# A change to a kernel

A Trainium2 kernel in raw Bass. Each change is traced through the code before it is run; then its result is given, and at the end why.

## The inputs

From the reference program:

~~~python
kernel_name = 'mk_decoder_preln_d2_seqx_r4_d52c7d'
~~~

The reference program's inputs, by name, type and shape:

~~~text
x: float32 [2, 1024, 256]
ctx_1024: float32 [2, 64, 256]
L0_attn_Wq: float32 [256, 1024]
L0_attn_Wkv: float32 [256, 2048]
L0_attn_Wo: float32 [1024, 256]
L0_attn_bo: float32 [256]
L0_attn_rel_emb: float32 [32, 16]
L0_xattn_Wq: float32 [256, 512]
L0_xattn_Wk: float32 [256, 512]
L0_xattn_Wv: float32 [256, 512]
L0_xattn_Wo: float32 [512, 256]
L0_xattn_bo: float32 [256]
L0_ffn_norm_weight: float32 [256]
L0_ffn_gate_weight: bfloat16 [8, 256]
L0_ffn_gate_bias: bfloat16 [8]
L0_ffn_mlp1_weight: bfloat16 [8, 512, 256]
L0_ffn_mlp1_bias: bfloat16 [8, 512]
L0_ffn_mlp2_weight: bfloat16 [8, 256, 256]
L0_ffn_mlp2_bias: bfloat16 [8, 256]
L1_attn_la_wqs: float32 [16, 256, 64]
L1_attn_la_wks: float32 [16, 256, 64]
L1_attn_la_wvs: float32 [16, 256, 64]
L1_attn_la_pw: float32 [1024, 256]
L1_attn_la_pb: float32 [256]
L1_attn_la_g: float32 [256]
L1_attn_la_b: float32 [256]
L1_attn_lf_w1: float32 [256, 1024]
L1_attn_lf_b1: float32 [1024]
L1_attn_lf_w2: float32 [1024, 256]
L1_attn_lf_b2: float32 [256]
L1_attn_lf_g: float32 [256]
L1_attn_lf_b: float32 [256]
L1_attn_sa_wqs: float32 [16, 256, 64]
L1_attn_sa_wks: float32 [16, 256, 64]
L1_attn_sa_wvs: float32 [16, 256, 64]
L1_attn_sa_pw: float32 [1024, 256]
L1_attn_sa_pb: float32 [256]
L1_attn_sa_g: float32 [256]
L1_attn_sa_b: float32 [256]
L1_attn_pf_w1: float32 [256, 1024]
L1_attn_pf_b1: float32 [1024]
L1_attn_pf_w2: float32 [1024, 256]
L1_attn_pf_b2: float32 [256]
L1_attn_pf_g: float32 [256]
L1_attn_pf_b: float32 [256]
L1_xattn_W_qa: float32 [8, 256, 256]
L1_xattn_b_qa: float32 [8, 256]
L1_xattn_W_ka: float32 [8, 256, 256]
L1_xattn_b_ka: float32 [8, 256]
L1_xattn_W_va: float32 [8, 256, 256]
L1_xattn_b_va: float32 [8, 256]
L1_xattn_W_qt: float32 [8, 256, 256]
L1_xattn_b_qt: float32 [8, 256]
L1_xattn_W_kt: float32 [8, 256, 256]
L1_xattn_b_kt: float32 [8, 256]
L1_xattn_W_vt: float32 [8, 256, 256]
L1_xattn_b_vt: float32 [8, 256]
L1_xattn_W_o: float32 [8, 256, 256]
L1_xattn_b_o: float32 [8, 256]
L1_xattn_W_ffn: float32 [8, 256, 256]
L1_xattn_b_ffn: float32 [8, 256]
L1_xattn_gamma: float32 [8, 256]
L1_xattn_beta: float32 [8, 256]
L1_xattn_gating_factor: float32 [8]
L1_ffn_Wg: float32 [256, 8]
L1_ffn_A: float32 [8, 256, 16]
L1_ffn_B: float32 [8, 16, 256]
~~~

## The kernel

This version passes the check below. Parts that the changes do not touch are left out, as marked.

~~~python
import math
from contextlib import ExitStack
import numpy as np
import concourse.bass as bass
from concourse import mybir
F32 = mybir.dt.float32
F32R = mybir.dt.float32r
BF16 = mybir.dt.bfloat16
ALU = mybir.AluOpType
ACT = mybir.ActivationFunctionType
AX = mybir.AxisListType
P = 128
D = 256
KC = D // P
B, T = 2, 1024
N = B * T
CH = 512
NT = CH // P
NCH = N // CH
PT = 2
CP = PT * P
NP = N // CP
BP = T // CP
EPS = 1e-5
H0, DH = 16, 64
HP = H0 // 2
NKEY = 64
XH, WIN = 8, 4
WK = NKEY // WIN
E0, I0 = 8, 256
LIMIT, ALPHA = 7.0, 1.702
SEG = 32
FF = 1024
EH, EHD = 8, 32
R = 16
BUCKETS = 32
STRIP = T + T - P
HUGE = 3.0e38
class Signals:
    def __init__(self, nc, phase):
        self.nc, self.phase, self.made, self.ctx = nc, phase, {}, ExitStack()
    def __call__(self, name):
        if name not in self.made:
            self.made[name] = self.ctx.enter_context(self.nc.semaphore(f"{self.phase}_{name}"))
        return self.made[name]
    def reserve(self, names):
        for name in names.split():
            self(name)
    def zero(self, g):
        for s in self.made.values():
            g.sem_clear(s)
    def free(self):
        self.ctx.close()
class Banks:
    def __init__(self, sig, banks, units):
        self.sig, self.banks, self.units = sig, banks, units
        self.at = {u: i for i, u in enumerate(units)}
    def __call__(self, stage, n):
        return self.banks[self.at[stage, n] % len(self.banks)]
    def take(self, pe, stage, n):
        i = self.at[stage, n]
        if i >= len(self.banks):
            holder, m = self.units[i - len(self.banks)]
            pe.wait_ge(self.sig(f"{holder}_out"), m + 1)
        return self(stage, n)
class Turns:
    def __init__(self, psum):
        self.psum, self.count, self.unit, self.holder, self.taken = psum, 0, {}, {}, {}
    def add(self, sig, units, banks):
        for stage, n in units:
# ... lines 71 to 78 left out
    def __init__(self, turns, sig):
        self.turns, self.sig = turns, sig
    def __call__(self, stage, n):
        return self.turns.psum[:, self.turns.unit[self.sig.phase, stage, n][0], :]
    def take(self, pe, stage, n):
        held = self.turns.unit[self.sig.phase, stage, n][1]
        if held:
            sig, holder, m = held
            pe.wait_ge(sig(f"{holder}_out"), m + 1)
        return self(stage, n)
class Chain:
    def __init__(self, eng, sem):
        self.eng, self.sem, self.n = eng, sem, 0
    def __call__(self, instruction):
        instruction.then_inc(self.sem, 1)
        self.n += 1
        self.eng.wait_ge(self.sem, self.n)
def spread(ap, n):
    return ap.unsqueeze(2).broadcast_to([ap.shape[0], ap.shape[1], n])
def over_tiles(ap, n):
    return ap.unsqueeze(1).broadcast_to([ap.shape[0], n, ap.shape[1]])
def norm_buffers(sb, name, tiles=PT):
    return sb(f"{name}_st", [P, tiles, 6]), sb(f"{name}_mv", [P, tiles, 2]), sb(f"{name}_rs", [P, tiles])
def norm_stats(v, sig, ln, s, x, buffers):
    st, mv, _ = buffers
    tiles = st.shape[1]
    if s:
        v.wait_ge(sig(f"{ln}_eps"), s)
        v.wait_ge(sig(f"{ln}_h"), tiles * s)
    for t in range(tiles):
        v.bn_stats(st[:, t, :], x[:, t, :]).then_inc(sig(f"{ln}_stats"), 1)
    for t in range(tiles):
        v.wait_ge(sig(f"{ln}_stats"), tiles * s + t + 1)
        v.bn_aggr(mv[:, t, :], st[:, t, :]).then_inc(sig(f"{ln}_var"), 1)
def norm_rstd(g, sig, ln, s, buffers, mhalf):
    _, mv, rs = buffers
    tiles = rs.shape[1]
    g.wait_ge(sig(f"{ln}_var"), tiles * (s + 1))
    if s:
        g.wait_ge(sig(f"{ln}_h"), tiles * s)
    g.tensor_scalar(rs[:, :], mv[:, :, 1], EPS, None, ALU.add).then_inc(sig(f"{ln}_eps"), 1)
    g.wait_ge(sig(f"{ln}_eps"), s + 1)
    g.tensor_tensor(rs[:, :], rs[:, :], mhalf[:, 0:tiles], ALU.pow).then_inc(sig(f"{ln}_rstd"), 1)
def norm_apply(v, sig, ln, s, x, out, buffers):
    _, mv, rs = buffers
    v.wait_ge(sig(f"{ln}_rstd"), s + 1)
    for t in range(rs.shape[1]):
        v.tensor_scalar(out[:, t, :], x[:, t, :], mv[:, t, 0:1], rs[:, t:t + 1],
                        ALU.subtract, ALU.mult).then_inc(sig(f"{ln}_h"), 1)
def halves(bank):
    return bank.rearrange("p (m n) -> p m n", m=2)
def tiles_of(bank):
    return bank.rearrange("p (t d) -> p t d", t=PT)
def part_columns(pe, sig, banks, stage, n, rows, ident, dt=F32):
    bank = banks.take(pe, stage, n)
    if dt != F32:
        bank = bank.bitcast(dt)
    for k in range(KC):
        for t in range(PT):
            last = pe.transpose(bank[:, (k * PT + t) * P:(k * PT + t + 1) * P], rows[:, t, k * P:(k + 1) * P], ident[:, :])
    last.then_inc(sig(f"{stage}_ps"), 1)
def part_projected(pe, sig, banks, stage, s, weight, cols, count):
    for u in range(count // 2):
        bank = banks.take(pe, stage, s * (count // 2) + u)
# ... lines 143 to 148 left out
def part_rows(pe, sig, banks, stage, n, cols, weight, pieces, width=D):
    bank = banks.take(pe, stage, n)
    for t in range(PT):
        for k in range(pieces):
            last = pe.matmul(bank[:, t * D:t * D + width], cols[:, k, t * P:(t + 1) * P], weight[:, k, :],
                             start=k == 0, stop=k == pieces - 1)
    last.then_inc(sig(f"{stage}_ps"), 1)
def passes(pieces):
    return [(wp, cp, k) for wp, cp in ((0, 0), (1, 0), (0, 1)) for k in range(pieces)]
def split_projected(pe, sig, banks, stage, s, weight, cols, count, parts=None):
    terms = passes(KC)
    for u in parts or range(count // 2):
        bank = banks.take(pe, stage, s * (count // 2) + u)
        for i in range(2):
            m = 2 * u + i
            for n, (wp, cp, k) in enumerate(terms):
                last = pe.matmul(bank[:, i * CP:(i + 1) * CP], weight[:, wp, k, m * P:(m + 1) * P], cols[:, cp, k, :],
                                 start=n == 0, stop=n == len(terms) - 1)
        last.then_inc(sig(f"{stage}_ps"), 1)
def split_rows(pe, sig, banks, stage, n, cols, weight, pieces):
    terms = passes(pieces)
    bank = banks.take(pe, stage, n)
# ... lines 171 to 187 left out
def top_two_weights(v, sig, name, chain, rev, w, combine, s, made=False):
# ... lines 189 to 194 left out
    first, second = (w["e1"][:, :], w["e"][:, :]) if made else (c[:, 1, :], c[:, 2, :])
# ... lines 196 to 216 left out
def prepare(nc, A, S, K, psum, hT, raw, W):
    ident, identb, mhalf = K["ident"], K["identb"], K["mhalf"]
    with ExitStack() as ctx:
        sig = Signals(nc, "s")
        def sb(name, shape, dt=F32):
            return ctx.enter_context(nc.sbuf_tensor(f"s_{name}", shape, dt))
# ... lines 223 to 232 left out
        gate = sb("gate", [P, 1])
# ... lines 234 to 236 left out
        units = [(c, k) for c in range(NCH) for k in range(KC)]
        empty = [(1, "table_out", 4), (2, "table_out", 4), (3, "table_out", 4), (4, "kb_out", 2),
                 (5, "bv_out", 1), (6, "ek_out", 4), (7, "ek_out", 8), (0, "ev_out", 1)]
        with nc.Block() as block:
# ... lines 241 to 351 left out
            def _(v):
# ... lines 353 to 362 left out
                v.tensor_copy(vrow[:, :], psum[:, 5, :]).then_inc(sig("bv_out"), 1)
# ... lines 364 to 386 left out
                for u, (c, k) in enumerate(units):
                    v.wait_ge(sig("hT_hi"), u + 1)
                    cols = slice(c * CH, (c + 1) * CH)
                    v.tensor_tensor(hT[1][:, k, cols], psum[:, empty[u][0], :], hT[0][:, k, cols].bitcast(F32), ALU.subtract)
        return [sig]
def self_attention(nc, A, S, K, psum, early):
    ident = K["ident"]
    with ExitStack() as ctx:
        def sb(name, shape, dt=F32, lies=None):
            if lies is not None:
                move_on(nc, ctx, f"a_{name}", lies)
            return ctx.enter_context(nc.sbuf_tensor(f"a_{name}", shape, dt))
        hT = [sb("hT_hi", [P, KC, N], F32R), sb("hT_lo", [P, KC, N], F32R)]
        raws = [sb(f"raw{r}", [P, KC, 3 * P]) for r in range(2)]
        Ws = [sb(f"W{r}", [P, 2, KC, 3 * P], F32R, lies=32) for r in range(2)]
# ... lines 402 to 410 stand in the diff
        pT = sb("pT", [P, 2, 2, KT, GQ])
        o = sb("o", [P, 2, GQ])
        blocks = [(pair, b) for pair in range(HP) for b in range(B)]
        tiles = [(pair, b, qt) for pair, b in blocks for qt in range(KT)]
        NI, NG = len(tiles), len(tiles) // 2
        parts = [("k", 0), ("k", 1), ("q", 0), ("q", 1)] + [("v", c) for c in range(KT // 2)]
        NU = len(parts)
        ACT_V = NU - 4
        units = [(pair, b, what, c) for pair, b in blocks for what, c in parts]
        bank_p, bank_o = psum[:, 7, :], psum[:, 6, :]
        def unit_bank(u):
            return psum[:, u, :] if u < NU else bank_p
        def scores_banks(hl):
            return psum[:, 2 * hl:2 * hl + 2, :]
        def probs(st, j):
            n, hl = st // 2, st % 2
# ... lines 427 to 432 stand in the diff
                def load_strips(pair):
                    for hl in range(2):
                        row = S["table"][pair * 2 + hl:pair * 2 + hl + 1, :]
                        sp.dma_start(strip[:, pair % 2, hl, :],
                                     bass.AP(row.tensor, row.offset, [[1, P], [1, STRIP]])).then_inc(sig(f"ld_strip{pair % 2}"), 16)
# ... lines 438 to 461 left out
            def _(pe):
# ... lines 463 to 478 left out
                def transposed(n, hl):
                    st = 2 * n + hl
                    pe.wait_ge(sig("scaled"), st + 1)
                    for j, emptied in enumerate(("pT_act", "pT_dve")):
                        if st:
                            pe.wait_ge(sig(emptied), st)
                        for k in range(4):
                            kt = 4 * j + k
                            last = pe.transpose(psum[:, 4 + j, k * P:(k + 1) * P], sm[:, st % RING, kt * P:(kt + 1) * P], ident[:, :])
                        last.then_inc(sig("p_ps"), 1)
# ... lines 489 to 503 left out
                def project(u):
# ... lines 505 to 516 left out
                    else:
                        for t in range(2):
# ... lines 519 to 522 left out
                            for k in range(KC):
                                last = pe.matmul(bank[:, t * 2 * P:t * 2 * P + P], hT[1][:, k, tile], W[:, 0, k, 2 * P:3 * P],
                                                 start=False, stop=k == KC - 1)
                    last.then_inc(sig("proj_ps"), 1)
                for u in range(NU):
                    project(u)
                scores(0)
                for n in range(NI):
# ... lines 531 to 541 stand in the diff
            def _(a):
                def exps(st):
                    a.wait_ge(sig("biased"), st + 1)
                    at = st % SUMS
                    if st >= SUMS:
                        a.wait_ge(sig("scaled"), st - SUMS + 1)
                    a.activation(sm[:, st % RING, :], sm[:, st % RING, :], ACT.Exp, scale=-1.0,
                                 bias=mn[:, at:at + 1], accum_out=rsum[:, at:at + 1]).then_inc(sig("exps"), 1)
                def emptied(st):
                    a.wait_ge(sig("p_ps"), 2 * st + 1)
                    a.activation(probs(st, 0), psum[:, 4, :].rearrange("p (k q) -> p k q", k=4), ACT.Copy).then_inc(sig("pT_act"), 1)
# ... lines 553 to 557 left out
                def project(u):
                    _, b, what, c = units[u]
                    bank = unit_bank(u)
                    a.wait_ge(sig("proj_ps"), u + 1)
                    if what == "k":
                        if u % NU == 0 and u >= 2 * NU:
                            a.wait_ge(sig("scores"), 2 * KT * (u // NU - 1))
                        last = a.activation(KH[:, b, c * CH:(c + 1) * CH], bank, ACT.Copy)
                    elif what == "q":
                        last = a.activation(QH[:, b, (1 - c) * CH:(2 - c) * CH], bank[:, ::-1], ACT.Copy, scale=-DH ** -0.5)
                    else:
                        if u % NU == ACT_V and u >= 2 * NU:
                            a.wait_ge(sig("o_ps"), KT // 2 * (u // NU - 1))
                        last = a.activation(V[:, b, 2 * c:2 * c + 2, :], bank.rearrange("p (t s n) -> p t s n", t=2, s=2)[:, :, 0, :], ACT.Copy)
                    last.then_inc(sig("proj_hi"), 1)
                def split(pair):
# ... lines 574 to 576 left out
                    a.activation(Ws[pair % 2][:, 0, :, :], raws[pair % 2][:, :, :], ACT.Copy).then_inc(sig("w_hi"), 1)
# ... lines 578 to 581 left out
                for n in range(NI):
# ... lines 583 to 585 left out
                    if n + 1 < NI:
                        exps(2 * n + 2)
                    emptied(2 * n + 1)
                    if n + 1 < NI:
# ... lines 590 to 599 stand in the diff
                    at = st % SUMS
                    g.wait_ge(sig("inverse"), st + 1)
                    g.tensor_tensor(sm[:, st % RING, :], sm[:, st % RING, :], rsum[:, at:at + 1].broadcast_to([P, T]),
# ... lines 603 to 608 stand in the diff
            @block.vector
            def _(v):
                def biased(st):
# ... lines 612 to 618 left out
                    at = st % SUMS
                    v.tensor_tensor_reduce(out=sm[:, st % RING, :], in0=scores_banks(hl).rearrange("p c n -> p (c n)"),
                                           in1=strip[:, pair % 2, hl, qt * P:qt * P + T],
                                           scale=1.0, scalar=HUGE, op0=ALU.add, op1=ALU.min,
# ... lines 623 to 626 left out
                def inverted(st):
                    v.wait_ge(sig("exps"), st + 1)
                    at = st % SUMS
                    v.reciprocal(rsum[:, at:at + 1], rsum[:, at:at + 1]).then_inc(sig("inverse"), 1)
                def project(u):
                    _, b, what, c = units[u]
                    bank = unit_bank(u)
                    v.wait_ge(sig("proj_hi"), u + 1)
                    if what == "k":
                        tok = slice(c * CH, (c + 1) * CH)
                        last = v.tensor_tensor(KL[:, b, tok], bank, KH[:, b, tok].bitcast(F32), ALU.subtract)
                    elif what == "q":
                        tok = slice((1 - c) * CH, (2 - c) * CH)
                        last = v.scalar_tensor_tensor(QL[:, b, tok], bank[:, ::-1], -DH ** -0.5, QH[:, b, tok].bitcast(F32),
                                                      ALU.mult, ALU.subtract)
                    else:
                        rows = V[:, b, 2 * c:2 * c + 2, :]
                        last = v.tensor_tensor(rows, rows, bank.rearrange("p (t s n) -> p t s n", t=2, s=2)[:, :, 1, :], ALU.add)
                    last.then_inc(sig("proj_out"), 1)
                def split(pair):
                    v.wait_ge(sig("w_hi"), pair)
                    v.tensor_tensor(Ws[pair % 2][:, 1, :, :], raws[pair % 2][:, :, :], Ws[pair % 2][:, 0, :, :].bitcast(F32),
                                    ALU.subtract).then_inc(sig("w_lo"), 1)
                for u in range(NU):
                    project(u)
                biased(0)
                biased(1)
# ... lines 654 to 670 stand in the diff
def load_rows(sp, have, s, rows):
    for dst, src in rows:
# ... lines 673 to 676 left out
def mixture_rows(A, S, slots, s):
# ... lines 678 to 684 left out
def past_to(at, lies):
    return at + (lies - at) % LINE
def move_on(nc, ctx, name, lies):
    skip = (lies - nc.sbuf_base) % LINE
    if skip:
        ctx.enter_context(nc.sbuf_tensor(f"{name}_lies", [P, skip // 4], F32))
def mixture_slot(nc, ctx, r):
    return [ctx.enter_context(nc.sbuf_tensor(f"b_{name}_in{r}", shape, F32))
            for name, shape in (("oT", [P, HP, CP]), ("x", [P, PT, D]), ("kb", [P, 4 * 2 * WK]), ("vb", [P, 512]))]
def mixture_early(nc, ctx, A, S):
    def sb(name, shape, dt=F32):
        return ctx.enter_context(nc.sbuf_tensor(f"b_{name}", shape, dt))
    early = {"have": Signals(nc, "bw"), "nw": sb("nw", [P, D]), "gw": sb("gw", [P, KC, E0], BF16), "gb": sb("gb", [P, E0], BF16),
# ... lines 698 to 717 stand in the diff
        return ctx.enter_context(nc.sbuf_tensor(f"b_{name}", shape, dt))
    wo, bwq, bwo, bo_a, bo_b, nw, gw, gb = (early[n] for n in ("wo", "bwq", "bwo", "bo_a", "bo_b", "nw", "gw", "gb"))
    w2b = sb("w2b", [P, E0, KC, D], BF16)
    where = {"attended": early["wo_at"], "raw": early["bwq_at"], "crossed": nc.sbuf_base}
# ... lines 722 to 728 stand in the diff
    G = PT * XH
    pr, pT = sb("pr", [P, G, WK]), sb("pT", [P, CP])
    where["mixed"] = nc.sbuf_base
    w1 = sb("w1", [P, KC, E0 * 2 * I0], BF16)
    w2 = sb("w2", [P, E0, KC, D], F32R, lies=96)
    b1b, b1 = sb("b1b", [P, E0, 2, KC], BF16), sb("b1", [P, E0, KC])
    NB, ONE = E0 * KC, 32
# ... lines 736 to 739 left out
    bn, mn = norm_buffers(sb, "bn"), norm_buffers(sb, "mn")
    mx = sb("mx", [P, G])
# ... lines 742 to 754 left out
    def order(s):
        every = [("up", s - 2, 0), ("up", s - 2, 1), ("up", s - 2, 2), ("ay", s, 0), ("mb", s - 2, 0),
# ... lines 757 to 761 left out
        if s == NP:
            every = [("up", s - 2, 0), ("up", s - 2, 1), ("up", s - 2, 2), ("next", 0, "columns"), ("mb", s - 2, 0),
# ... lines 764 to 767 left out
        if s == NP + 1:
            every = [("up", s - 2, n) for n in range(4)] + [("mb", s - 2, 0)]
            for n in range(4):
                every += [("down", s - 2, n), ("up", s - 2, n + 4)]
                if n in (0, 2):
# ... lines 773 to 778 stand in the diff
    following = Signals(nc, "g")
    units = []
    for s in every_step:
        for stage, p, n in order(s):
            if stage == "next":
                units += [(following, "dT" if n == "columns" else "d" + n[0], 0 if n == "columns" else int(n[1]))]
            elif stage == "up":
# ... lines 786 to 794 left out
    for signals, stage, n in units:
        turns.add(signals, [(stage, n)], range(8))
    banks = turns.of(sig)
# ... lines 798 to 839 left out
    def tensor(pe, then):
# ... lines 841 to 907 left out
        def up(s, e):
# ... lines 909 to 911 left out
            for part, stage in enumerate(("ug", "ul")):
                bank = banks.take(pe, stage, s * E0 + e)
                for m in range(KC):
                    at = e * 2 * I0 + part * I0 + m * P
# ... lines 916 to 932 left out
        for s in every_step:
            for stage, p, n in order(s):
# ... lines 935 to 940 left out
                elif stage[0] == "m":
# ... lines 942 to 944 left out
            if s == 0:
                pe.wait_ge(sig("wide"), 1)
# ... lines 947 to 955 stand in the diff
            if n >= ER:
                a.wait_ge(sig("m_act"), n - ER + 1)
            for m in range(KC):
                last = a.activation(gs[:, n % ER, m, :], banks("ug", n)[:, m * CP:(m + 1) * CP],
                                    ACT.Gelu_apprx_sigmoid, bias=b1[:, e, m:m + 1])
            last.then_inc(sig("ug_out"), 1)
        def high(s, e):
# ... lines 963 to 966 left out
            a.activation(act_hi[:, e % 2, :, :], act[:, e % 2, :, :], ACT.Copy).then_inc(sig("m_hi"), 1)
        def first_sums(q):
            if q:
                a.wait_ge(sig("m_out"), q)
# ... lines 971 to 977 stand in the diff
                    gated(q, e)
                high(q, 0)
# ... lines 980 to 1015 left out
            if front:
                for u in range(2):
                    a.wait_ge(sig("bq_ps"), 2 * s + u + 1)
                    a.activation(qT[:, 2 * u:2 * u + 2, :], halves(banks("bq", 2 * s + u)), ACT.Copy,
                                 scale=DH ** -0.5).then_inc(sig("bq_out"), 1)
# ... lines 1021 to 1052 left out
            if front:
                for u in range(2):
                    a.wait_ge(sig("bv_ps"), 2 * s + u + 1)
                    a.activation(bo[:, 0, 2 * u:2 * u + 2, :], halves(banks("bv", 2 * s + u)), ACT.Copy).then_inc(sig("bv_hi"), 1)
# ... lines 1057 to 1061 left out
    def gpsimd(g, then):
        def low(s, e):
            n = s * E0 + e
            g.wait_ge(sig("m_hi"), n + 1)
            g.tensor_tensor(act_lo[:, e % 2, :, :], act[:, e % 2, :, :], act_hi[:, e % 2, :, :].bitcast(F32),
                            ALU.subtract).then_inc(sig("m_lo"), 1)
# ... lines 1068 to 1077 stand in the diff
            if middle:
                g.wait_ge(sig("m_ss"), PT * s)
                g.tensor_scalar(ss[:, :], ss[:, :], 1.0 / D, EPS, ALU.mult, ALU.add).then_inc(sig("m_ms"), 1)
                g.wait_ge(sig("m_ms"), s)
                g.tensor_tensor(ss[:, :], ss[:, :], mhalf[:, 0:PT], ALU.pow).then_inc(sig("m_rms"), 1)
# ... lines 1083 to 1091 left out
                g.tensor_tensor(x1[:, :, :], x1[:, :, :], over_tiles(bo_b[:, :], PT), ALU.add).then_inc(sig("x1_bo"), 1)
# ... lines 1093 to 1098 left out
                g.tensor_tensor(pr[:, :, :], pr[:, :, :], spread(mx[:, :], WK), ALU.mult).then_inc(sig("b_probs"), 1)
# ... lines 1100 to 1109 left out
                g.tensor_tensor(x3[:, q % 2, :, :], x2[:, q % XR, :, :], mo[:, :, :], ALU.add).then_inc(sig("x3"), 1)
            if s == 0:
                for signals in old:
# ... lines 1113 to 1122 stand in the diff
                v.wait_ge(sig("bq_ps"), 2 * s)
            v.tensor_tensor(hT[:, 1, :, :], halves(banks("bT", s)), hT[:, 0, :, :].bitcast(F32),
                            ALU.subtract).then_inc(sig("bT_out"), 1)
        def low_outputs(s):
            for u in range(2):
                v.wait_ge(sig("bv_hi"), 2 * s + u + 1)
                if s:
                    v.wait_ge(sig("by_ps"), s)
                v.tensor_tensor(bo[:, 1, 2 * u:2 * u + 2, :], halves(banks("bv", 2 * s + u)),
                                bo[:, 0, 2 * u:2 * u + 2, :].bitcast(F32), ALU.subtract).then_inc(sig("bv_out"), 1)
# ... lines 1133 to 1147 left out
        def weighted(s, e):
# ... lines 1149 to 1151 left out
            for t in range(PT):
                last = v.scalar_tensor_tensor(acc[:, t, :], banks("m2", n)[:, t * D:(t + 1) * D],
                                              comb[:, s % 2, t, e:e + 1], acc[:, t, :], ALU.mult, ALU.add)
            last.then_inc(sig("m2_out"), 1)
        def summed(s):
            v.wait_ge(sig("m2_out"), E0 * (s + 1))
            chain(v.tensor_copy(accb[:, :, :], acc[:, :, :]))
            if s:
                v.wait_ge(sig("x3"), s)
# ... lines 1161 to 1167 stand in the diff
                v.wait_ge(sig("br_ps"), 1)
                v.tensor_copy(b1r[0:NB, :], banks("br", 0)[0:NB, 0:P]).then_inc(sig("br_out"), 1)
# ... lines 1170 to 1225 left out
                v.tensor_tensor(x1[:, :, :], tiles_of(banks("ay", s)), slots[s % 2][1][:, :, :], ALU.add).then_inc(sig("ay_out"), 1)
                v.wait_ge(sig("ay_out"), s + 1)
                norm_stats(v, sig, "bn", s, x1, bn)
            if middle:
# ... lines 1230 to 1232 left out
                for t in range(PT):
                    v.scalar_tensor_tensor(nr[:, t, :], normed[:, t, :], ss[:, t:t + 1], nw[:, :],
                                           ALU.mult, ALU.mult).then_inc(sig("m_normed"), 1)
# ... lines 1236 to 1239 left out
                clipped(q, 3)
            if front:
# ... lines 1242 to 1253 stand in the diff
                    low_columns(s)
                weighted(q, 1)
                clipped(q, 4)
            if middle:
                v.wait_ge(sig("mg_ps"), s)
                v.tensor_tensor(lg[:, :, :], banks("mg", p)[:, 0:PT * E0].rearrange("p (t e) -> p t e", t=PT),
                                over_tiles(gb[:, :], PT), ALU.add).then_inc(sig("mg_out"), 1)
# ... lines 1261 to 1267 left out
            if front:
                v.wait_ge(sig("bs_ps"), s + 1)
                sc = banks("bs", s)[:, 0:G * WK].rearrange("p (g k) -> p g k", k=WK)
# ... lines 1271 to 1273 left out
                v.tensor_tensor(pr[:, :, :], sc, spread(mx[:, :], WK), ALU.subtract).then_inc(sig("bs_out"), 1)
# ... lines 1275 to 1284 left out
            if back:
# ... lines 1286 to 1291 left out
                    low_outputs(s)
                weighted(q, 5)
# ... lines 1294 to 1300 stand in the diff
                    v.wait_ge(sig("x3"), s - XR + 1)
                v.tensor_tensor(x2[:, s % XR, :, :], tiles_of(banks("by", s)), x1[:, :, :], ALU.add).then_inc(sig("by_out"), 1)
                v.wait_ge(sig("by_out"), s + 1)
            if s == 0:
                v.wait_ge(have("w2b"), 16 * 3)
# ... lines 1306 to 1308 left out
                v.tensor_copy(w2[:, :, :, :], w2b[:, :, :, :]).then_inc(sig("wide"), 1)
                v.memset(b1r[:, :], 0.0).then_inc(sig("ones"), 1)
                v.tensor_copy(pick[:, :, :], ident[:, 0:NB].rearrange("p (n o) -> p n o", o=1).broadcast_to([P, NB, CP])).then_inc(sig("ones"), 1)
# ... lines 1312 to 1324 left out
def group_attentions(nc, A, S, K, psum, before):
    ident, mhalf, eye = K["ident"], K["mhalf"], K["eye"]
    NG = 2 * NP
# ... lines 1328 to 1331 left out
    sig, have = before["following"], Signals(nc, "gw")
# ... lines 1333 to 1337 left out
    room, where = before["where"], {}
    def over(holder, name, shape, dt=F32, lies=None):
        where[name] = room[holder] = room[holder] if lies is None else past_to(room[holder], lies)
# ... lines 1341 to 1343 left out
        both = over(holder, name, [P, 2, pieces, width], F32R, lies)
        return name, both, nc.alloc_sbuf_tensor_at(f"g_{name}_raw", [P, pieces, width], F32, offset=where[name] + pieces * width * 4)
    FH = FF // P
    split = [weight("raw", "wq", KC, H0 * DH, 32), weight("crossed", "wk", KC, H0 * DH, 32), weight("attended", "wv", KC, H0 * DH, 96)]
    eT = over("attended", "eT", [P, 2, KC, CP], F32R, lies=96)
    qT, kT = over("crossed", "qT", [P, HP, CP]), over("crossed", "kT", [P, HP, CP])
    val = over("crossed", "val", [P, PT, H0 * DH])
    pr = over("crossed", "pr", [P, 2, H0, SEG])
# ... lines 1352 to 1359 left out
    wq, wk, wv, pw, w1, w2 = (both for _, both, _ in split)
# ... lines 1361 to 1364 left out
    mx = over("free", "mx", [P, 2, H0])
# ... lines 1366 to 1375 left out
    units = []
    for s in range(NG):
        back = s > 0
# ... lines 1379 to 1396 left out
    banks = turns.of(sig)
# ... lines 1398 to 1403 left out
        at = s % NP * CP
# ... lines 1405 to 1729 left out
    def low_part(v, ph, i):
        v.wait_ge(sig("w_hi"), len(split) * ph + i + 1)
        v.tensor_tensor(split[i][1][:, 1, :, :], whole(i), split[i][1][:, 0, :, :].bitcast(F32),
                        ALU.subtract).then_inc(sig("w_lo"), 1)
# ... lines 1734 to 1754 left out
        def transposed(s, t):
            v.wait_ge(sig("d_probs"), PT * s + t + 1)
            if s:
                v.wait_ge(sig("do_ps"), 4 * s)
            v.transpose(prT[:, t, :, :], pr[:, t, :, :]).then_inc(sig("d_turned"), 1)
# ... lines 1760 to 1863 left out
def context_and_low_rank(nc, A, S, K, psum, out, before, stored):
    ident, mhalf, rev = K["ident"], K["mhalf"], K["rev"]
    sig, have = Signals(nc, "e"), Signals(nc, "ew")
    past, where, NG = before["sig"], dict(before["where"], free=before["free"]), before["tiles"]
    def over(holder, name, shape, dt=F32):
        made = nc.alloc_sbuf_tensor_at(f"e_{name}", shape, dt, offset=where[holder])
        where[holder] += (math.prod(shape[1:]) * 4 + 31) // 32 * 32
        return made
    def sb(name, shape, dt=F32):
        return over("free", name, shape, dt)
    wq, cs = over("wq", "wq", [P, 4, KC, D]), over("wq", "cs", [P, 2, T])
    x = over("wk", "x", [P, NP, PT, D])
    wq2 = over("wv", "wq2", [P, 4, 2, KC, D], F32R)
    hT = over("eT", "hT", [P, 2, KC, CP], F32R)
    qT = over("qT", "qT", [P, 2, 2, KC, CP])
    ek, ev = over("kT", "ek", [P, B, 2, KC, 4 * NKEY]), over("pw", "ev", [P, B, D])
    pr = over("val", "pr", [P, PT, EH, P])
# ... lines 1881 to 1883 left out
    pT = over("pw", "pT", [P, EH, CP])
    vec, bias = over("pw", "vec", [P, 4, D]), over("pw", "bias", [P, 2, D], F32R)
# ... lines 1886 to 1891 left out
    wo = over("w2", "wo", [P, KC, D])
    hw, hwT = over("w2", "hw", [P, PT, E0 * R]), over("w2", "hwT", [P, 1, CP])
    bq, gb = sb("bq", [P, 4, KC]), sb("gb", [P, 2, KC])
    even, mean = sb("even", [P, P]), sb("mean", [P, P], F32R)
    HALF = P // 2
    NU = PT * KC
    nmx, total = sb("nmx", [P, NU, 4]), sb("total", [P, NU, 4])
    en, yn, fn = (norm_buffers(sb, n) for n in ("en", "yn", "fn"))
    best, at = sb("best", [P, PT, E0]), sb("at", [P, PT, E0], mybir.dt.uint32)
# ... lines 1901 to 1903 left out
        every = [("es", s, n) for n in range(NU)] + [
            ("gT", s - 1, 0), ("eT", s + 1, 0), ("ep", s, 0), ("ew", s - 1, 0), ("ep", s, 1), ("eq", s + 1, 0),
            ("ep", s, 2), ("eq", s + 1, 1), ("ep", s, 3), ("eq", s + 1, 2), ("fh", s - 2, 0), ("eo", s, 0), ("eo", s, 1),
            ("eq", s + 1, 3), ("fo", s - 2, 0), ("fT", s - 1, 0), ("ey", s, 0), ("fl", s - 1, 0)]
# ... lines 1908 to 1916 left out
    last = NG - 1
# ... lines 1918 to 1923 left out
        for stage, p, n in order(s):
            if (stage, p) != ("es", 0):
                turns.add(sig, [(stage, p * per.get(stage, 1) + n)], (7,) if stage == "fl" else range(7))
    banks = turns.of(sig)
# ... lines 1928 to 2004 left out
        bank = banks.take(pe, stage, s)
# ... lines 2006 to 2013 left out
        bank = banks.take(pe, "gb", 0)
# ... lines 2015 to 2055 left out
    def tensor(pe):
        for s in every_step:
            for stage, p, n in order(s):
                if (stage, p) == ("es", 0):
                    continue
                if stage in ("eT", "eq", "es", "ep", "eo"):
                    attention(pe, stage, p, n)
                else:
                    behind(pe, stage, p)
# ... lines 2065 to 2167 left out
    def gpsimd(g, result):
        def probs(s, i):
            g.wait_ge(sig("e_inv"), NU * s + i + 1)
            part = pr[:, i // KC, 4 * (i % KC):4 * (i % KC) + 4, :]
            g.tensor_tensor(part, part, spread(total[:, i, :], P), ALU.mult).then_inc(sig("e_probs"), 1)
        for s in every_step:
            front, back = 0 <= s < NP, 0 < s <= NP
            if back:
                norm_rstd(g, sig, "yn", s - 1, yn, mhalf)
            if front:
                for i in range(NU):
                    probs(s, i)
            if s == 0:
                result(NG - 1)
            if back:
                norm_rstd(g, sig, "fn", s - 1, fn, mhalf)
            if s + 2 < NP:
                norm_rstd(g, sig, "en", s + 2, en, mhalf)
            if s + 1 < NP:
                queries(g, s + 1, 0)
                queries(g, s + 1, 1)
# ... lines 2189 to 2211 left out
    def low_part(v, i):
        v.wait_ge(sig("w_hi"), i + 1)
        v.tensor_tensor(wq2[:, i, 1, :, :], wq[:, i, :, :], wq2[:, i, 0, :, :].bitcast(F32),
                        ALU.subtract).then_inc(sig("w_lo"), 1)
# ... lines 2216 to 2371 left out
        last = context_and_low_rank(nc, A, S, K, psum, out, groups, stored)
# ... lines 2373 to 2398 left out
    def scratch(name, shape, dt=F32):
        return nc.dram_tensor(name, shape, dt, kind="Internal").ap()
    S = {"table": scratch("table", [H0, 2 * T]),
         "kb": scratch("kb", [B * WIN, P, 4 * 2 * WK]), "vb": scratch("vb", [B * WIN, P, 512]),
         "ek": scratch("ek", [B, P, 2 * KC * 4 * NKEY]), "ev": scratch("ev", [B, P, D]),
         "oT": scratch("oT", [HP, P, N]), "x3": scratch("x3", [N, D]), "x3p": scratch("x3p", [N, D]),
         "a2p": scratch("a2p", [N, D]), "x4p": scratch("x4p", [N, D])}
    with ExitStack() as ctx:
        K = {name: ctx.enter_context(nc.sbuf_tensor(name, shape, dt))
             for name, shape, dt in (("ident", [P, P], F32), ("identb", [P, P], BF16), ("eye", [P, SEG], F32),
                                     ("rev", [P, E0], F32), ("mhalf", [P, N // P], F32))}
        psum = ctx.enter_context(nc.psum_tensor("psum", [P, 8, 512], F32))
# ... lines 2411 to 2453 left out
def _layout(i):
# ... lines 2455 to 2470 left out
    A = {
# ... lines 2472 to 2499 left out
def kernel(**inputs):
# ... lines 2501 to 2504 left out
    for name, a in {**_layout({k: np.asarray(v) for k, v in inputs.items()}), **_tables()}.items():
        a = np.ascontiguousarray(a)
        arrays[f"in_{name}"] = a
        A[name] = nc.dram_tensor(f"in_{name}", a.shape, mybir.dt.from_np(a.dtype), kind="ExternalInput").ap()
# ... lines 2509 to 2511 left out
~~~

## The check

Each version is built for the chip and then run in the instruction-level simulator with its race detector on. The run must end, and the outputs must be finite and agree with the reference within bounds. A version can fail by a data race, a semaphore race, a deadlock, NaN or inf, wrong values, a read of memory that it has not written, or a refusal by the build. The simulator fills memory that was never written with NaN and refuses most reads of bytes that still belong to an earlier tile. The race detector takes semaphore waits and drains, with what follows from them, as order. Queue order serves between TensorE's matmuls and transposes, except in the row-tile case below; on another engine it does not order a compute instruction's write after an earlier compute instruction's read, whatever the distance. It also counts as data races, when nothing orders them, two engines on one PSUM bank and 32-partition quadrant, reads included; two matmuls from different row tiles of one tiling mode into one bank and quadrant; and two Pool instructions in which different Q7 cores both read or both write the same 16 partitions, the cores being counted from each operand's start partition. A wait on an engine's compute instruction covers its earlier compute instructions. Most reads of SBUF or PSUM bytes last written under another tensor's name are refused, padding included.

## Change 1, to the kernel above

~~~diff
--- before.py
+++ after.py
@@ -402,9 +402,9 @@
         old = prepare(nc, A, S, K, psum, hT, raws[0], Ws[0])
         KT = T // P
         GQ = 2 * P
+        strip = sb("strip", [P, 2, 2, STRIP])
         QH, QL, KH, KL = (sb(n, [P, B, T], F32R, lies) for n, lies in (("QH", 32), ("QL", 32), ("KH", 96), ("KL", 96)))
         V = sb("V", [P, B, KT, P])
-        strip = sb("strip", [P, 2, 2, STRIP])
         RING, SUMS = 4, 12
         sm = sb("sm", [P, RING, T])
         mn, rsum = sb("mn", [P, SUMS]), sb("rsum", [P, SUMS])
@@ -427,6 +427,8 @@
             qt = tiles[n][2]
             return pT[:, n // 2 % 2, hl, 4 * j:4 * j + 4, (qt % 2) * P:(qt % 2 + 1) * P]
         sig = Signals(nc, "a")
+        tail = NI - NU
+        first = first_mixture_tile(nc, A, K, bank_p, early, sb, sig, len(units))
         with nc.Block() as block:
             @block.sync
             def _(sp):
@@ -531,11 +533,13 @@
                     if n + 1 < NI:
                         scores(n + 1)
                     transposed(n, 0)
+                    if n < tail:
+                        project(NU + n)
+                    else:
+                        first["tensor"](pe, n - tail)
+                    transposed(n, 1)
                     if n > 1:
                         values(n // 2 - 1, n % 2)
-                    transposed(n, 1)
-                    if NU + n < len(units):
-                        project(NU + n)
                 values(NG - 1, 0)
                 values(NG - 1, 1)
             @block.scalar
@@ -590,10 +594,13 @@
                         exps(2 * n + 3)
                     if NU + n < len(units):
                         project(NU + n)
+                    else:
+                        first["scalar"](a, n - tail)
                     if n % (2 * KT) == 2 and n // (2 * KT) + 1 < HP:
                         split(n // (2 * KT) + 1)
                 stored(NG - 2)
                 stored(NG - 1)
+                first["scalar"](a, NU)
             @block.gpsimd
             def _(g):
                 def scaled(st):
@@ -603,6 +610,8 @@
                                     ALU.mult).then_inc(sig("scaled"), 1)
                 for st in range(2 * NI):
                     scaled(st)
+                    if st >= 2 * tail - 1:
+                        first["gpsimd"](g, st - 2 * tail)
                     if st == 2:
                         for signals in old:
                             signals.zero(g)
@@ -654,17 +663,24 @@
                 inverted(0)
                 for n in range(NI):
                     inverted(2 * n + 1)
-                    if n and NU + n - 1 < len(units):
+                    if 0 < n <= tail:
                         project(NU + n - 1)
+                    if n > tail:
+                        first["vector_head"](v, n - tail)
                     if n + 1 < NI:
                         biased(2 * n + 2)
+                    if n > tail:
+                        first["vector_middle"](v, n - tail)
                     emptied(2 * n)
                     if n + 1 < NI:
                         biased(2 * n + 3)
                         inverted(2 * n + 2)
+                    if n >= tail:
+                        first["vector_end"](v, n - tail)
                     emptied(2 * n + 1)
                     if n % (2 * KT) == 3 and n // (2 * KT) + 1 < HP:
                         split(n // (2 * KT) + 1)
+                first["vector_head"](v, NU)
     for signals in old:
         signals.free()
     return [sig]
@@ -698,20 +714,181 @@
              "wo": sb("wo", [P, HP, D]), "wo_at": nc.sbuf_base - HP * D * 4, "slot": mixture_slot(nc, ctx, 0),
              "bo_a": sb("bo_a", [P, D]), "bo_b": sb("bo_b", [P, D]),
              "bwq": sb("wq", [P, KC, 512]), "bwq_at": nc.sbuf_base - KC * 512 * 4, "bwo": sb("bwo", [P, 4, D])}
+    early["end"] = nc.sbuf_base
     early["weights"] = [("wo", early["wo"][:, :, :], A["a_wo"]), ("bias", early["bo_a"][:, :], A["a_bo"]),
                         ("bias", early["bo_b"][:, :], A["b_bo"]), ("wq", early["bwq"][:, :, :], A["b_wq"]),
                         ("bwo", early["bwo"][:, :, :], A["b_wo"]), ("gate", early["nw"][:, :], A["m_nw"]),
                         ("gate", early["gw"][:, :, :], A["m_gw"]), ("gate", early["gb"][:, :], A["m_gb"])]
     early["rows"] = mixture_rows(A, S, [early["slot"]], 0)
-    return early
-def cross_and_mixture(nc, ctx, A, S, K, psum, early, old):
-    ident, identb, mhalf, rev = K["ident"], K["identb"], K["mhalf"], K["rev"]
-    sig, have = Signals(nc, "b"), early["have"]
+    early["sig"] = sig = Signals(nc, "b")
     sig.reserve("ay_out ay_ps bT_hi bT_out bT_ps b_exp b_inv b_probs bn_eps bn_h bn_rstd bn_stats bn_var bp_out bp_ps bq_out bq_ps "
                 "br_out br_ps bs_out bs_ps bv_hi bv_out bv_ps by_out by_ps ld0 ld1 m2_out m2_ps mT_out mT_ps m_act m_combine m_exp "
                 "m_gap m_hi m_lo m_ms m_normed m_out m_rms m_ss mb_out mb_ps mc_out mc_ps mg_out mg_ps mn_eps mn_h mn_rstd "
                 "mn_stats mn_var ones st0 st1 ug_out ug_ps ul_out ul_ps v_chain w_hi w_lo wide x1_bo x3 x_bo")
-    have.reserve("rows0 rows1 w1 w2b")
+    early["have"].reserve("wo bias wq bwo gate rows0")
+    return early
+class OneBank:
+    def __init__(self, bank):
+        self.bank = bank
+    def __call__(self, stage, n):
+        return self.bank
+    def take(self, pe, stage, n):
+        return self.bank
+def mixture_places(at, made):
+    w2b = made("w2b", [P, E0, KC, D], BF16, at)
+    at += E0 * KC * D * 2
+    slot = at
+    at += (HP * CP + PT * D + 4 * 2 * WK + 512) * 4
+    at = past_to(at, 32)
+    bwq2 = made("wq_2", [P, 2, KC, 512], F32R, at)
+    at += 2 * KC * 512 * 4
+    bwo2 = made("bwo_2", [P, 2, 4, D], F32R, at)
+    at += 2 * 4 * D * 4
+    x1 = made("x1", [P, PT, D], F32, at)
+    at += PT * D * 4
+    h = made("h", [P, PT, D], F32, at)
+    at = past_to(at + PT * D * 4, 96)
+    hT = made("hT", [P, 2, KC, CP], F32R, at)
+    at += 2 * KC * CP * 4
+    qT = made("qT", [P, 4, CP], F32, at)
+    at = past_to(at + 4 * CP * 4, 96)
+    bo = made("bo", [P, 2, 4, CP], F32R, at)
+    at += 2 * 4 * CP * 4
+    pr = made("pr", [P, PT * XH, WK], F32, at)
+    at += PT * XH * WK * 4
+    pT = made("pT", [P, CP], F32, at)
+    at += CP * 4
+    return {"w2b": w2b, "slot": slot, "wq_2": bwq2, "bwo_2": bwo2, "x1": x1, "h": h, "hT": hT, "qT": qT, "bo": bo, "pr": pr,
+            "pT": pT, "end": at}
+def first_mixture_tile(nc, A, K, bank, early, sb, past, projected):
+    ident, mhalf = K["ident"], K["mhalf"]
+    sig, have = early["sig"], early["have"]
+    banks = OneBank(bank)
+    at = early["end"]
+    where = mixture_places(at, lambda name, shape, dt, at: nc.alloc_sbuf_tensor_at(f"t_{name}", shape, dt, offset=at))
+    bwq2, bwo2, x1, h, hT, qT, bo, pr, pT = (where[n] for n in ("wq_2", "bwo_2", "x1", "h", "hT", "qT", "bo", "pr", "pT"))
+    split = [("wq", early["bwq"], bwq2), ("bwo", early["bwo"], bwo2)]
+    oT_in, x_in, kb_in, vb_in = early["slot"]
+    G = PT * XH
+    bn, mx = norm_buffers(sb, "tn"), sb("tx", [P, G])
+    def tensor(pe, k):
+        if k == 0:
+            pe.wait_ge(past("proj_out"), projected)
+            pe.wait_ge(have("rows0"), 16 * 4)
+            pe.wait_ge(have("wo"), 16)
+            part_rows(pe, sig, banks, "ay", 0, oT_in, early["wo"], HP)
+        elif k == 1:
+            pe.wait_ge(sig("ay_out"), 1)
+            pe.wait_ge(sig("bn_h"), PT)
+            part_columns(pe, sig, banks, "bT", 0, h, ident)
+        elif k == 2:
+            pe.wait_ge(sig("bT_out"), 1)
+            pe.wait_ge(sig("w_lo"), 1)
+            split_projected(pe, sig, banks, "bq", 0, bwq2, hT, 4, [0])
+        elif k == 3:
+            pe.wait_ge(sig("bq_out"), 1)
+            split_projected(pe, sig, banks, "bq", 0, bwq2, hT, 4, [1])
+        elif k == 4:
+            pe.wait_ge(sig("bq_out"), 2)
+            for t in range(PT):
+                for m in range(4):
+                    cols = slice(t * P + m * 2 * WK, t * P + (m + 1) * 2 * WK)
+                    last = pe.matmul(bank[:, cols], qT[:, m, t * P:(t + 1) * P], kb_in[:, m * 2 * WK:(m + 1) * 2 * WK],
+                                     start=True, stop=True)
+            last.then_inc(sig("bs_ps"), 1)
+        elif k == 5:
+            pe.wait_ge(sig("b_probs"), 1)
+            for t in range(PT):
+                last = pe.transpose(bank[:, t * P:(t + 1) * P],
+                                    pr[:, t * XH:(t + 1) * XH, :].rearrange("p g k -> p (g k)"), ident[:, :])
+            last.then_inc(sig("bp_ps"), 1)
+        else:
+            u = k - 6
+            pe.wait_ge(sig("bp_out"), 1)
+            if u:
+                pe.wait_ge(sig("bv_out"), u)
+            for i in range(2):
+                m = 2 * u + i
+                last = pe.matmul(bank[:, i * CP:(i + 1) * CP], vb_in[:, m * P:(m + 1) * P], pT[:, :], start=True, stop=True)
+            last.then_inc(sig("bv_ps"), 1)
+    def scalar(a, k):
+        if k == 0:
+            for name, raw, both in split:
+                a.wait_ge(have(name), 16)
+                a.activation(both[:, 0, :, :], raw[:, :, :], ACT.Copy).then_inc(sig("w_hi"), 1)
+        elif k == 1:
+            a.wait_ge(sig("bT_ps"), 1)
+            a.activation(hT[:, 0, :, :], halves(bank), ACT.Copy).then_inc(sig("bT_hi"), 1)
+        elif k in (2, 3):
+            u = k - 2
+            a.wait_ge(sig("bq_ps"), u + 1)
+            a.activation(qT[:, 2 * u:2 * u + 2, :], halves(bank), ACT.Copy, scale=DH ** -0.5).then_inc(sig("bq_out"), 1)
+        elif k == 4:
+            a.wait_ge(sig("bs_out"), 1)
+            a.activation(pr[:, :, :], pr[:, :, :], ACT.Exp).then_inc(sig("b_exp"), 1)
+        elif k == 5:
+            a.wait_ge(sig("bp_ps"), 1)
+            a.activation(pT[:, :], bank[:, 0:CP], ACT.Copy).then_inc(sig("bp_out"), 1)
+        elif k in (6, 7):
+            u = k - 6
+            a.wait_ge(sig("bv_ps"), u + 1)
+            a.activation(bo[:, 0, 2 * u:2 * u + 2, :], halves(bank), ACT.Copy).then_inc(sig("bv_hi"), 1)
+    def gpsimd(g, i):
+        if i == -1:
+            g.wait_ge(have("bias"), 32)
+            g.wait_ge(have("rows0"), 16 * 4)
+            g.tensor_tensor(x_in[:, :, :], x_in[:, :, :], over_tiles(early["bo_a"][:, :], PT), ALU.add).then_inc(sig("x_bo"), 1)
+        elif i == 2:
+            norm_rstd(g, sig, "bn", 0, bn, mhalf)
+        elif i == 5:
+            g.wait_ge(sig("bn_h"), PT)
+            g.tensor_tensor(x1[:, :, :], x1[:, :, :], over_tiles(early["bo_b"][:, :], PT), ALU.add).then_inc(sig("x1_bo"), 1)
+        elif i == 10:
+            g.wait_ge(sig("b_inv"), 1)
+            g.tensor_tensor(pr[:, :, :], pr[:, :, :], spread(mx[:, :], WK), ALU.mult).then_inc(sig("b_probs"), 1)
+    def low_part(v, i):
+        name, raw, both = split[i]
+        v.wait_ge(sig("w_hi"), i + 1)
+        v.tensor_tensor(both[:, 1, :, :], raw[:, :, :], both[:, 0, :, :].bitcast(F32), ALU.subtract).then_inc(sig("w_lo"), 1)
+    def vector_head(v, k):
+        if k == 2:
+            v.wait_ge(sig("bT_hi"), 1)
+            v.tensor_tensor(hT[:, 1, :, :], halves(bank), hT[:, 0, :, :].bitcast(F32), ALU.subtract).then_inc(sig("bT_out"), 1)
+        elif k == 5:
+            v.wait_ge(sig("b_exp"), 1)
+            v.tensor_reduce(mx[:, :], pr[:, :, :], AX.X, ALU.add).then_inc(past("t_chain"), 1)
+            v.wait_ge(past("t_chain"), 2)
+            v.reciprocal(mx[:, :], mx[:, :]).then_inc(sig("b_inv"), 1)
+        elif k in (7, 8):
+            u = k - 7
+            v.wait_ge(sig("bv_hi"), u + 1)
+            v.tensor_tensor(bo[:, 1, 2 * u:2 * u + 2, :], halves(bank), bo[:, 0, 2 * u:2 * u + 2, :].bitcast(F32),
+                            ALU.subtract).then_inc(sig("bv_out"), 1)
+    def vector_middle(v, k):
+        if k == 1:
+            norm_apply(v, sig, "bn", 0, x1, h, bn)
+            low_part(v, 0)
+        elif k == 2:
+            low_part(v, 1)
+    def vector_end(v, k):
+        if k == 0:
+            v.wait_ge(sig("x_bo"), 1)
+            v.wait_ge(sig("ay_ps"), 1)
+            v.tensor_tensor(x1[:, :, :], tiles_of(bank), x_in[:, :, :], ALU.add).then_inc(sig("ay_out"), 1)
+            v.wait_ge(sig("ay_out"), 1)
+            norm_stats(v, sig, "bn", 0, x1, bn)
+        elif k == 4:
+            v.wait_ge(sig("bs_ps"), 1)
+            sc = bank[:, 0:G * WK].rearrange("p (g k) -> p g k", k=WK)
+            v.tensor_reduce(mx[:, :], sc, AX.X, ALU.max).then_inc(past("t_chain"), 1)
+            v.wait_ge(past("t_chain"), 1)
+            v.tensor_tensor(pr[:, :, :], sc, spread(mx[:, :], WK), ALU.subtract).then_inc(sig("bs_out"), 1)
+    return {"tensor": tensor, "scalar": scalar, "gpsimd": gpsimd, "vector_head": vector_head, "vector_middle": vector_middle,
+            "vector_end": vector_end}
+def cross_and_mixture(nc, ctx, A, S, K, psum, early, old):
+    ident, identb, mhalf, rev = K["ident"], K["identb"], K["mhalf"], K["rev"]
+    sig, have = early["sig"], early["have"]
+    have.reserve("rows1 w1 w2b")
     def sb(name, shape, dt=F32, lies=None):
         if lies is not None:
             move_on(nc, ctx, f"b_{name}", lies)
@@ -722,7 +899,6 @@
     slots = [early["slot"], mixture_slot(nc, ctx, 1)]
     bwq2 = sb("wq_2", [P, 2, KC, 512], F32R, lies=32)
     bwo2 = sb("bwo_2", [P, 2, 4, D], F32R)
-    split = [("wq", bwq, bwq2), ("bwo", bwo, bwo2)]
     x1, h = sb("x1", [P, PT, D]), sb("h", [P, PT, D])
     hT = sb("hT", [P, 2, KC, CP], F32R, lies=96)
     qT, bo = sb("qT", [P, 4, CP]), sb("bo", [P, 2, 4, CP], F32R, lies=96)
@@ -773,6 +949,8 @@
                     every += [("next", 0, f"k{n // 2}")]
             every += [("down", s - 2, 4), ("next", 0, "k2"), ("down", s - 2, 5), ("next", 0, "k3"), ("down", s - 2, 6),
                       ("down", s - 2, 7)]
+        if s == 0:
+            every = [("by", 0, 0)]
         return [(stage, p, n) for stage, p, n in every if 0 <= p < NP]
     every_step = range(NP + 2)
     turns = Turns(psum)
@@ -947,9 +1125,6 @@
                 pe.transpose(banks.take(pe, "br", 0)[0:NB, 0:P], b1l[:, :], ident[:, :]).then_inc(sig("br_ps"), 1)
     def scalar(a, then):
         load_weights(a, have, weights)
-        for name, raw, both in split:
-            a.wait_ge(have(name), 16)
-            a.activation(both[:, 0, :, :], raw[:, :, :], ACT.Copy).then_inc(sig("w_hi"), 1)
         def gated(s, e):
             n = s * E0 + e
             a.wait_ge(sig("ug_ps"), n + 1)
@@ -971,7 +1146,7 @@
             a.wait_ge(sig("mb_ps"), q + 1)
             a.activation(acc[:, :, :], tiles_of(banks("mb", q)), ACT.Copy).then_inc(sig("mb_out"), 1)
         for s in every_step:
-            front, middle, back = s < NP, 0 < s <= NP, s > 1
+            front, middle, back = 0 < s < NP, 0 < s <= NP, s > 1
             p, q = s - 1, s - 2
             if s == NP + 1:
                 for e in range(3):
@@ -1068,10 +1243,8 @@
         def first_sum(s):
             loaded(g, s)
             g.tensor_tensor(slots[s % 2][1][:, :, :], slots[s % 2][1][:, :, :], over_tiles(bo_a[:, :], PT), ALU.add).then_inc(sig("x_bo"), 1)
-        g.wait_ge(have("bias"), 32)
-        first_sum(0)
         for s in every_step:
-            front, middle, back = s < NP, 0 < s <= NP, s > 1
+            front, middle, back = 0 < s < NP, 0 < s <= NP, s > 1
             p, q = s - 1, s - 2
             if middle:
                 norm_rstd(g, sig, "mn", p, mn, mhalf)
@@ -1113,10 +1286,6 @@
                     signals.zero(g)
     def vector(v, then):
         chain = Chain(v, sig("v_chain"))
-        def low_part(i):
-            name, raw, both = split[i]
-            v.wait_ge(sig("w_hi"), i + 1)
-            v.tensor_tensor(both[:, 1, :, :], raw[:, :, :], both[:, 0, :, :].bitcast(F32), ALU.subtract).then_inc(sig("w_lo"), 1)
         def low_columns(s):
             v.wait_ge(sig("bT_hi"), s + 1)
             if s:
@@ -1161,7 +1330,7 @@
             v.tensor_tensor(mo[:, :, :], xc[:, s % 2, :, :], accb[:, :, :], ALU.add).then_inc(sig("m_out"), 1)
             v.wait_ge(sig("m_out"), s + 1)
         for s in every_step:
-            front, middle, back = s < NP, 0 < s <= NP, s > 1
+            front, middle, back = 0 < s < NP, 0 < s <= NP, s > 1
             p, q = s - 1, s - 2
             if s == 1:
                 v.wait_ge(sig("ones"), 1)
@@ -1242,12 +1411,8 @@
                 if s:
                     v.wait_ge(sig("bT_ps"), s)
                 norm_apply(v, sig, "bn", s, x1, h, bn)
-            if s == 0:
-                low_part(0)
             if front and not back:
                 low_columns(s)
-            if s == 0:
-                low_part(1)
             if back:
                 activated(q, 2)
                 if front:
@@ -1294,7 +1459,7 @@
                 activated(q, 7)
             elif front:
                 low_outputs(s)
-            if front:
+            if s < NP:
                 v.wait_ge(sig("x1_bo"), s + 1)
                 v.wait_ge(sig("by_ps"), s + 1)
                 if s >= XR:
~~~

### Trace

1. The diff, hunk by hunk.
 - `strip` is allocated before `QH`; its size is unchanged.
 - `tail = NI - NU`, and `first_mixture_tile(...)` receives `bank_p` (PSUM bank 7).
 - PE loop: `project` moves before `transposed(n, 1)`, `values` moves after it, and a step of `first["tensor"]` runs from n = tail.
 - ACT, Pool and DVE loops each gain steps of the first tile.
 - `mixture_early` creates `Signals(nc, "b")`, records `early["end"]` and reserves load signals.
 - New: `OneBank`, `mixture_places`, `first_mixture_tile`, with tensors named `t_...`.
 - `cross_and_mixture` takes the signals from `early` and drops its `split` list.
 - `order(0)` becomes `[("by", 0, 0)]`.
 - `front` becomes `0 < s < NP` on ACT, Pool and DVE; the weight splits and `first_sum(0)` go.
 - The final sum's guard becomes `if s < NP:`.

2. Trip numbers. KT = 8, HP = 8, B = 2, so NI = 128. `parts` has 4 + 4 = 8 entries, so NU = 8, tail = 120 and there are 128 projection units. At n = 0 PE runs `project(8)`, at n = 119 `project(127)`, and n = 120..127 give k = 0..7. ACT also runs k = 8, which matches no branch. DVE heads run k = 1..7 in the loop and k = 8 after it. Pool runs i = -1 at st = 239 and ends at i = 15. The counts cover every branch.

3. Is bank 7 free at k = 0? `pe.wait_ge(past("proj_out"), projected)` asks for 128. DVE increments `proj_out` once per unit; unit 127 runs at n = 120, since `0 < n <= tail` gives `project(127)`, and it precedes `vector_end(v, 0)`. The value is reached, and the last reader of the bank is behind the wait.

4. Do the `t_` places overlay anything live? Offsets count from `early["end"]`, small alignment pads aside. `w2b` is 8192 bytes and the slot 3200 * 4 = 12800, reaching 20992. `wq_2` ends at 29184, `bwo_2` at 37376, `x1` at 39424, `h` at 41472, `hT` at 45568, `qT` at 49664, `bo` at 57856, `pr` at 58880 and `pT` at 59904.
 Self-attention places `hT_hi` and `hT_lo` at 0..32768, the raws to 38912, the `Ws` to 51200 and `strip` to 81920. Lines 402 to 410 come after these, and the printed order is taken as the address order.
 `strip[:, 0]` spans about 51200..66560, so `bo`, `pr` and `pT` lie in that half. At n = 120..127 the pair is 7, which reads `strip[:, 1]`. Pair 6 last read half 0 at n = 111. The moved `strip` is what makes the overlay fit.

5. Is the ACT write of `bwq2` at k = 0 ordered after PE's reads of `hT`? At n = 119 ACT runs `project(127)`, which waits `proj_ps` for 128. PE finished the reads of `hT` and `Ws` by then. Raws were last read by DVE's `split(7)`, whose `w_lo` precedes the projections of pair 7. That part is ordered.

6. Bank 7 through the steps. `ay`: PE writes and DVE reads before `ay_out`; `bT` waits `ay_out`. ACT reads before `bT_hi`; DVE waits `bT_hi`, then reads and increments `bT_out`; PE waits it before `bq`. `bq` unit 1 waits `bq_out` 1; `bs` waits 2. DVE reads before `bs_out`, and the chain through `b_exp`, `b_inv` and `b_probs` leads to `bp`. `bv` waits `bp_out`, then `bv_out` 1 for its second unit. No pair of engines meets in the bank.

7. Moved `bq` wait: `w_lo` 1 covers `low_part(v, 0)`, which splits `wq`, the only weight `bq` reads. Pool reads `mv` in `norm_rstd` at i = 2 behind `bn_var` 2. Its add into `x1` at i = 5 waits `bn_h` 2, so DVE's `norm_apply` reads are done. Pool has no PSUM operand, as the Trainium skill's PSUM page requires.

8. Can `rows0` arrive? PE waits `have("rows0")` for 64 at n = 120, before `values(59, 0)` on that same trip. Pool waits the same value before `scaled(240)`. Queries are placed reversed: `QH[:, b, (1 - c) * CH:(2 - c) * CH]` takes `bank[:, ::-1]`, so qt 6 and 7 of a block would hold tokens 255..0 if the columns of `hT` are in token order. Their output for pair 7, batch 0 would be group 59, which PE multiplies at n = 120 and 121, after the wait. If that holds and row set 0 means tokens 0..255 in `oT`, this is a cycle. The source slices of `mixture_rows` (678 to 684), the stores (553 to 557) and the load's place in the sync program (438 to 461) are left out, so the suspicion stays open.

9. Who writes what `cross_and_mixture` reads at s = 0? The retained lines there include `bwq2 = sb("wq_2", ...)`, `bwo2 = sb("bwo_2", ...)`, `x1, h = sb("x1", ...), sb("h", ...)`, and `qT, bo = ...`. The helper names them `b_...`. The first tile writes objects created by `nc.alloc_sbuf_tensor_at(f"t_{name}", ...)`. These are different tensors, although the order and sizes place them at the same bytes. `first_mixture_tile` returns only its six functions, and `where` is not put into `early`, so no `t_` handle reaches the later phase.

10. Is `b_x1` written before its first read? At s = 0 `front` is now false on DVE, so the write `x1 = ay + x` is skipped, as is the Pool add of `bo_b` within the front work. DVE still runs under `if s < NP:` the line `v.tensor_tensor(x2[:, s % XR, :, :], tiles_of(banks("by", s)), x1[:, :, :], ALU.add)`. `v.wait_ge(sig("x1_bo"), s + 1)` is met by the early Pool instruction, which wrote `t_x1`. The read under `b_x1` therefore finds bytes last written under `t_x1`. The check refuses such a read. If the addresses differed, the bytes would instead hold another tensor's data or nothing, which is refused too.

11. The same holds for the weights. The ACT loop over `split` and DVE's `low_part` are removed here, so no printed line writes `b_wq_2` or `b_bwo_2`. `b_bo` for tile 0 was filled only as `t_bo`. The `by` matmuls of tile 0, kept in `order(0)`, would be the earlier reader, but their body is in omitted lines; the `x1` read is printed and suffices.

12. Removed waits. `have("bias")`, `have("wq")` and `have("bwo")` reappear in the first tile. `ay_out`, `bT_out`, `bq_out` and `bv_out` keep counts 1, 1, 2, 2, so the later thresholds in s still match. `t_chain` belongs to the attention signals and reaches 2 before its last wait of 2.

13. Ranking. The fault in steps 9 to 11 rests on printed lines and is met on every schedule that reaches the mixture phase. The wait on `rows0` could stop the run earlier, but only under a mapping that is not printed. The forecast is a refused read of bytes held under the `t_` names.

Verdict before the run: it reads memory that it has not written, or goes out of bounds (chance of passing: 7 in 100).

### Result

The version read memory that it had not written, or went out of bounds.

~~~text
RuntimeError: Attempt to read data for sbuf tensor b_bo (id: 102) accessed memory that's potentially conflicting with
  - t_bo_434 (line 768, 
~~~

## Trying a fix

Steps 9 to 11 found it: `b_bo` (id 102) is step 11's unfilled tensor; `t_bo_434`, made at line 768, the `mixture_places` call, holds its bytes; the message is cut there. The repair must hand every `t_` tensor on, covering `x1` and both weights, and reserve their space.

~~~diff
--- before.py
+++ after.py
@@ -766,5 +766,5 @@
     banks = OneBank(bank)
     at = early["end"]
-    where = mixture_places(at, lambda name, shape, dt, at: nc.alloc_sbuf_tensor_at(f"t_{name}", shape, dt, offset=at))
+    early["first"] = where = mixture_places(at, lambda name, shape, dt, at: nc.alloc_sbuf_tensor_at(f"t_{name}", shape, dt, offset=at))
     bwq2, bwo2, x1, h, hT, qT, bo, pr, pT = (where[n] for n in ("wq_2", "bwo_2", "x1", "h", "hT", "qT", "bo", "pr", "pT"))
     split = [("wq", early["bwq"], bwq2), ("bwo", early["bwo"], bwo2)]
@@ -898,11 +898,8 @@
     where = {"attended": early["wo_at"], "raw": early["bwq_at"], "crossed": nc.sbuf_base}
     slots = [early["slot"], mixture_slot(nc, ctx, 1)]
-    bwq2 = sb("wq_2", [P, 2, KC, 512], F32R, lies=32)
-    bwo2 = sb("bwo_2", [P, 2, 4, D], F32R)
-    x1, h = sb("x1", [P, PT, D]), sb("h", [P, PT, D])
-    hT = sb("hT", [P, 2, KC, CP], F32R, lies=96)
-    qT, bo = sb("qT", [P, 4, CP]), sb("bo", [P, 2, 4, CP], F32R, lies=96)
+    held = early["first"]
+    bwq2, bwo2, x1, h, hT, qT, bo, pr, pT = (held[n] for n in ("wq_2", "bwo_2", "x1", "h", "hT", "qT", "bo", "pr", "pT"))
+    sb("held", [P, (held["end"] - nc.sbuf_base) // 4])
     G = PT * XH
-    pr, pT = sb("pr", [P, G, WK]), sb("pT", [P, CP])
     where["mixed"] = nc.sbuf_base
     w1 = sb("w1", [P, KC, E0 * 2 * I0], BF16)
~~~

Tile 0's `by` and final sum now read `bo`, `bwo2` and `x1` under the names that wrote them, and later tiles reuse the same handles. `b_held` reserves the bytes up to `end`, so `where["mixed"]` keeps its address if the mixture phase starts at `early["end"]`. The remaining risk is work for tile 1 that a left-out line keeps under `front` at s = 0, or a left-out wait on a count; either could deadlock. Passing is more likely than not. Chance of passing: 77 in 100.

The patched version passed the check.

The run confirms that passing on the objects removes the refusal, with all steps of the first tile kept; the patched version was not run on a chip. This removes the mismatch of names, adds no order and gives up nothing of the change. If the two sets lay on the same bytes, the program does the same on a chip with and without the patch, and the patch only quiets the check. "Must hand every `t_` tensor on" is too wide: nine go over, while `w2b` stays `b_w2b`, since no printed line fills `t_w2b`. That `by` reads `bo` and `bwo2` was a guess at left-out lines.

## Why change 1 failed

The check states the rule: most reads of SBUF or PSUM bytes last written under another tensor's name are refused. Before the change `cross_and_mixture` both filled and read its own tensors for tile 0, so those bytes were read under the name that had written them.

A chip has no tensor names. Sizes, order and the 32 and 96 alignment agree in both lists, so the two sets likely lay on the same bytes, with the right values. That rests on `nc.sbuf_base` at entry equalling `early["end"]`, which is not printed. On a chip: not run.

The trace in hindsight. Step 4 is false in one detail: by its own sums `bo` starts 1536 bytes below `strip`, so its head lies over `Ws[1]` and not in half 0 of `strip`; the wait on `proj_ps` in step 5 orders that part, so the slip did no harm. Steps 9 to 11 decided it; step 11 named `by` as the earlier reader, through `b_bo`, while step 10 rested on the later `x1` read.

Step 8 left a possible cycle over `rows0` open on left-out lines. The failing run got as far as a `b_bo` read, and the patched version keeps those waits and passes, so there is no such cycle. Step 10's claims that the `x1` write and the `bo_b` add are skipped rest on guards left out.

To carry over. When part of a phase is moved earlier onto hand-placed buffers, check that the later phase reads what the early part wrote through the very tensor objects that wrote it; this check refuses most reads of those bytes under a second name that has not rewritten them, even at equal addresses.
